# A change to a kernel

A Trainium2 kernel in raw Bass for eight cores. Each change is traced through the code before it is run; then its result is given, and at the end why.

## The inputs

From the reference program:

~~~python
kernel_name = 'mk_hybrid_d1_jaxref_1024_1b0abb'
~~~

The reference program's inputs, by name, type and shape, before any split over the cores:

~~~text
L0_attn_a_x: float32 [8, 2048, 1024]
L0_attn_a_Wq: float32 [1024, 1024]
L0_attn_a_Wk: float32 [1024, 1024]
L0_attn_a_Wv: float32 [1024, 1024]
L0_attn_a_Wo: float32 [1024, 1024]
L0_attn_a_bo: float32 [1024]
L0_attn_a_lambda_q1: float32 [64]
L0_attn_a_lambda_k1: float32 [64]
L0_attn_a_lambda_q2: float32 [64]
L0_attn_a_lambda_k2: float32 [64]
L0_attn_a_delta_gain: float32 [8]
L0_attn_a_cos_head_delta: float32 [8]
L0_attn_a_cos_logit_scale_raw: float32 []
L0_attn_a_subln_weight: float32 [128]
L0_attn_b_W_qkv: float32 [1024, 3072]
L0_attn_b_W_o: float32 [1024, 1024]
L0_ffn_kernel: float32 [1024, 1024]
L0_ffn_bias: float32 [1024]
L0_ffn_a: float32 [1024, 16]
L0_ffn_b: float32 [16, 1024]
~~~

## The kernel

This version passes the check below. Parts that the changes do not touch are left out, as marked.

~~~python
import contextlib
import math
from functools import partial
import numpy as np
import concourse.bass as bass
import concourse.mybir as mybir
from concourse.bass_utils import run_bass_kernel_spmd
F32 = mybir.dt.float32
BF16 = mybir.dt.bfloat16
AX = mybir.AxisListType.X
OP = mybir.AluOpType
AF = mybir.ActivationFunctionType
N_CORES = 8
T = 2048
D = 1024
NCH = 8
QT = 512
NQT = T // QT
HA = 8
# ... lines 20 to 27 left out
MAGIC = 12582912.0
QA = 256
NKS = 8
# ... lines 31 to 41 left out
NUA = NQT * 2 * HA
NSA = NUA * NKS
def ap_of(t, offset, dims):
    return bass.AP(t.tensor if isinstance(t, bass.AP) else t, offset, dims)
# ... lines 46 to 68 left out
def order_one():
    seq, norms = [], []
# ... lines 71 to 93 left out
    for pair in range(2):
        two = (2 * pair, 2 * pair + 1)
        todo = [(t, hf, tb) for t in two for hf in range(2) for tb in range(4)]
        def next_v():
# ... lines 98 to 101 left out
            if pair == 1:
                seq.append(("quant",))
        for t in two:
            for h in range(HA):
                qk("q", t, h)
                if pair == 0 and t == 0:
                    seq.extend(second[h])
                if pair == 1:
                    seq.append(("quant",))
        for t in two:
            for h in range(HA):
                qk("k", t, h)
                if pair == 0:
                    seq.append((("stats", "apply")[h % 2], 8 + 4 * t + h // 2))
                if pair == 1:
                    seq.append(("quant",))
                if (pair == 0 and t == 1) or (pair == 1 and h % 2 == 1):
# ... lines 119 to 124 stand in the diff
        self.gens, self.calls, self.clock, self.credit, self.out = [], [], 0, 0.0, []
        self.n_ln = NTB
        self.group_bank, self.n_lora = [], 0
        self.banks = []
# ... lines 129 to 134 left out
    def put(self, *label):
        self.out.append(label)
    def later(self, steps, fn):
        self.calls.append((self.clock + steps, fn))
    def vector(self, steps, cost, *label, then=None):
        self.later(steps, lambda: self.dve.append((cost, label, then)))
# ... lines 141 to 144 left out
        for _, fn in due:
# ... lines 146 to 163 left out
        name, before = self.banks.pop(0)
# ... lines 165 to 169 left out
        for hf in range(2):
# ... lines 171 to 213 left out
    def ffn(self, b, second, stat):
# ... lines 215 to 229 left out
        for hf in range(2):
            j = self.take_bank()
            self.f_at[stage, b, hf] = j
            for c in range(NCH):
                self.put("f_mm", b, hf, c, j)
                yield 1
            self.put("f_end", b, hf, j)
# ... lines 237 to 243 left out
    def added(self, b, hf, j, stat):
        self.freed.add(j)
        if hf and stat:
            self.put_later(1, "x2_st", b)
        elif hf:
# ... lines 249 to 262 stand in the diff
        if n == 0:
            self.put("xload", 2)
            self.put("xload", 3)
        for b in two:
            yield from self.out_proj(b, True)
        if last:
            self.put("wq_load", len(self.group_bank) - 1)
        if two[1] == 11:
            self.put("wk_load", len(self.group_bank) - 1)
        for b in two:
            yield from self.ffn(b, "a2", True)
    def keep(self, b, i):
        self.put("xn3_st" if b // 4 == 2 else "xs_turn", b, i)
        self.kept.add(b)
    def project(self, groups, first):
        for g in range(first, first + len(groups)):
# ... lines 279 to 284 left out
            if groups[g - first][0] == "v":
                self.made.add(groups[g - first])
# ... lines 287 to 291 left out
        for b in range(4):
            self.put("xload", b)
    def close(self, g, groups, first):
        e = groups[g - first]
        self.put("p_end", g)
        self.made.add(e)
        if e == ("k", NQT - 1, HA - 1):
            self.put("wo_load", g)
    def after_b(self, t):
        four = range(4 * t, 4 * t + 4)
        for b in four:
# ... lines 303 to 311 stand in the diff
    def values(t):
        return [("v", t, hf, tb) for hf in range(2) for tb in range(4)]
    ahead = heads("k", 0) + heads("k", 1) + values(0) + heads("q", 0) + heads("q", 1)
# ... lines 315 to 322 left out
def plan_background(blocks):
    p = Pace()
    work = {}
    def step(key, rate, cap, room=ANY):
# ... lines 327 to 333 stand in the diff
        if u >= 0 and s % NKS == 6 and u % HA == HA - 1 and u < NUA - 1:
            p.gens.append(p.after_a(u // HA))
    ahead, behind = project_order()
# ... lines 337 to 339 left out
    for g in range(len(ahead)):
        if g == LAST_PAIR:
            p.gens.append(p.after_a(NTB // 2 - 1))
        step(("k", g), 6, 6)
    n = 0
    while p.gens or p.calls or p.dve:
# ... lines 346 to 351 left out
    p.gens = [p.project(behind, len(ahead))]
# ... lines 353 to 368 left out
    while p.gens or p.calls or p.dve:
        step(("end_b", n), 1e9, 1e9)
        n += 1
    return p, work
def build_program():
# ... lines 374 to 376 left out
    di = {}
    def dram_in(name, shape):
        di[name] = nc.dram_tensor(name, list(shape), F32, kind="ExternalInput").ap()
# ... lines 380 to 391 stand in the diff
        dram_in(w, (128, 128))
    d_out = nc.dram_tensor("out", [T, D], F32, kind="ExternalOutput").ap()
    d_x2t = nc.dram_tensor("x2", [T, D], F32, kind="Internal").ap()
    d_xn3 = nc.dram_tensor("xn3", [T, D], BF16, kind="Internal").ap()
    d_amax = nc.dram_tensor("amax", [128], F32, kind="Internal").ap()
    def sem(name):
        return base.enter_context(nc.semaphore(name))
    def sems(name, n):
        return [sem(f"{name}{i}") for i in range(n)]
    def sb(name, shape, dtype, stack=None):
        return (stack or base).enter_context(nc.sbuf_tensor(name, list(shape), dtype))
    def ps(name, stack, cols=QT):
        return stack.enter_context(nc.psum_tensor(name, [128, cols], F32))
    K = sb("K", (128, HA, T), BF16)
    V = sb("V", (128, 16, HB * VB), BF16)
    Q = sb("Q", (128, HA, T), BF16)
    wq = sb("wq", (128, NCH, D), BF16)
    x = sb("x", (128, 4, D), F32)
    xn = [sb(f"xn{i}", (128, NCH, QT), BF16) for i in range(2)]
# ... lines 411 to 417 stand in the diff
    qscale = sb("qscale", (128, 2), F32)
    am = sb("am", (128, 160), F32)
    st = sb("st", (128, NTB, 18), F32)
    nident = sb("nident", (128, 128), BF16)
# ... lines 422 to 427 stand in the diff
    blk = sb("c_blk", (128, 128), BF16, s1)
    ident = sb("c_ident", (128, 128), BF16, s1)
    sc = sb("sc", (128, 400), F32, s1)
# ... lines 431 to 439 left out
    Wo = sb("Wo", (128, NCH, D), BF16, s2)
    fbb = sb("fbb", (128, D), BF16, s2)
    sel = sb("sel", (128, 128), BF16, s2)
    wkb0 = sb("wkb0", (128, NCH, D // 2), BF16, s2)
    lora = [sb(f"lora{i}", (128, 128), BF16, s2) for i in range(2)]
# ... lines 445 to 475 left out
    xm = [ap_of(xn[1][:, :, :], xn[1][:, :, :].offset + 1024 * i,
# ... lines 477 to 502 left out
    seq1, norms, n_grp1 = order_one()
    blocks = [(t, c, j) for t in range(NQT) for c in range(HB // 2) for j in range(4 * t + 4)]
    NB = len(blocks)
    pace, work = plan_background(blocks)
# ... lines 507 to 532 left out
    def ln_rows(second, b):
        if second == "a2":
            return xm[b % 2]
        if second == "a3":
            return xm[2 + b % 2]
        return xb2[b % 4]
    d_x, d_w = sems("d_x", 4), sems("d_w", 6)
    d_c, d_sc, d_fa, d_fk, d_am = (sem(n) for n in ("d_c", "d_sc", "d_fa", "d_fk", "d_am"))
    d_nid, d_tri, d_wo = sem("d_nid"), sem("d_tri"), sem("d_wo")
    d_t1, d_yn, d_xt, d_x3 = sems("d_t1", 4), sems("d_yn", 4), sems("d_xt", 4), sems("d_x3", 4)
    d_x2, d_xs, d_yb, d_xb, d_out_s = (sems(n, 4) for n in ("d_x2", "d_xs", "d_yb", "d_xb", "d_out"))
    consts, ln_ag, ln_rs, ln_ap = (sem(n) for n in ("consts", "ln_ag", "ln_rs", "ln_ap"))
    turn_a, turn_v, t_act, t_ve = (sem(n) for n in ("turn_a", "turn_v", "t_act", "t_ve"))
# ... lines 546 to 552 stand in the diff
    yev, zz_po, rms_v, yt_po = (sem(n) for n in ("yev", "zz_po", "rms_v", "yt_po"))
    bg_mm, bg_ev = sem("bg_mm"), sem("bg_ev")
    g3, qb_a, p_ev, ro_w, ro_po = (sem(n) for n in ("g3", "qb_a", "p_ev", "ro_w", "ro_po"))
    pm3, d_perm, d_cs, d_qp = sem("pm3"), sem("d_perm"), sems("d_cs", 4), sems("d_qp", QB_RING)
    def qp_landed(n):
        return 64 * len(range(n, n_pm - 1, -QB_RING))
    vone, wo_po = sem("vone"), sem("wo_po")
    b_s, b_e, b_m, b_y, b_n, b_yt = (sem(n) for n in ("b_s", "b_e", "b_m", "b_y", "b_n", "b_yt"))
    def x_landed(b, stage):
        return 16 * (b // 4 + 1) + {"one": 0, "a": 64, "b": 128}[stage]
    def tensor_program(pe):
        def wait_turned(t):
# ... lines 565 to 567 left out
            else:
                for i in range(4):
                    pe.wait_ge(d_t1[i], 16 * (t - 1))
# ... lines 571 to 573 left out
        for e in seq1:
# ... lines 575 to 585 left out
            elif e[0] == "grp":
                _, kind, g, t, p, q = e
                if g >= 4:
                    pe.wait_ge(evac, g - 3)
# ... lines 590 to 604 left out
            elif e[0] == "norm":
                n = e[1]
                pe.wait_ge(sq, n + 1)
                if n >= 2:
                    pe.wait_ge(lnd, n - 1)
                pe.matmul(pss[n % 2][:, :], blk[:, :], sqb[n % 2][:, :], start=True,
                          stop=True).then_inc(ss, 1)
        def background(label):
# ... lines 613 to 621 left out
            def wait_bank():
                if before == "tanh":
                    pe.wait_ge(s_g, NSA)
# ... lines 625 to 630 left out
            if kind == "o_mm":
                _, b, hf, c, _ = label
                if c == 0:
                    if hf == 0:
# ... lines 635 to 639 left out
                        else:
                            if b == 0:
                                pe.wait_ge(wo_v, 8)
# ... lines 643 to 648 left out
                else:
                    lhs, rhs = Q[:, c, 128 * b:128 * (b + 1)], Wo[:, c, 512 * hf:512 * (hf + 1)]
                m = pe.matmul(bank, lhs, rhs, start=c == 0, stop=c == NCH - 1 and bool(second))
                if c == NCH - 1 and second:
                    m.then_inc(bg_mm, 1)
            elif kind == "o_bias":
# ... lines 655 to 661 stand in the diff
                _, b, c, _ = label
                if c == 0:
                    if b == 0 and not second:
                        pe.wait_ge(qz, 8)
# ... lines 666 to 674 left out
            elif kind == "f_mm":
                _, b, hf, c, _ = label
# ... lines 677 to 680 left out
            else:
                _, b, hf, _ = label
# ... lines 683 to 705 left out
        def step_d(s):
            u = s // NKS
            h, _ = qa_unit(u)
            if s:
                pe.wait_ge(s_g, s)
            if s % NKS == 0:
                pe.wait_ge(qn, u + 1)
            for jj in range(2):
                j = 2 * (s % NKS) + jj
                m = pe.matmul(pD[:, QA * jj:QA * (jj + 1)], K[:, h, 128 * j:128 * (j + 1)],
                              Qn[u % 2], start=True, stop=True)
            m.then_inc(s_d, 1)
        def step_y(s):
            u, k = s // NKS, s % NKS
            h, _ = qa_unit(u)
# ... lines 721 to 723 left out
            for jj in range(2):
                for sg in range(2):
                    for b in range(2):
                        m = pe.matmul(pY[sg][:, VA * b:VA * (b + 1)],
                                      E[s % E_RING][:, sg, jj, 128 * b:128 * (b + 1)],
                                      V[:, 2 * k + jj, VA * h:VA * (h + 1)],
                                      start=k == 0 and jj == 0 and b == 0,
# ... lines 731 to 736 stand in the diff
        for s in range(-3, NSA + NKS):
            u, k = (s - NKS) // NKS, s % NKS
            fresh = u >= 0 and k == 1
            if 0 <= s - 1 < NSA and not fresh:
                step_y(s - 1)
# ... lines 742 to 748 stand in the diff
            if 0 <= s + 1 < NSA and on_pe(s + 1):
                step_a(s + 1)
            if fresh:
                if s - 1 < NSA:
                    step_y(s - 1)
            else:
                for label in work.get(("a", s), ()):
                    background(label)
        def project(g, c0, c1):
            e = groups2[g]
            kind, t = e[0], e[1]
            if c0 == 0:
                if g < 4:
                    pe.wait_ge(s_e, NSA)
# ... lines 763 to 853 left out
        pe.wait_ge(ro_w, qk_no["q", 0, HA - 1] + 1)
# ... lines 855 to 865 left out
        for i in range(n_late["end_b"]):
            for label in work["end_b", i]:
                background(label)
    def vector_program(ve):
        own = [0]
        def mark(inst):
            inst.then_inc(v_own, 1)
            own[0] += 1
        ve.memset(bass.AP(Vb.tensor, Vb.offset + 128, [list(Vb.ap[0]), [HB * VB, 16], [VA, HA]]), 1.0)
# ... lines 875 to 879 left out
        def ln_stats(b, hf):
            mark(ve.bn_stats(st[:, b, 6 * hf:6 * hf + 6], x[:, b % 4, 512 * hf:512 * (hf + 1)]))
        def ln_aggr(b):
# ... lines 883 to 888 stand in the diff
                ve.wait_ge(d_fk, 16 * (hf + 1))
                for i in range(4):
                    m = ve.reduce_max(am[:, 4 * hf + i:4 * hf + i + 1], x[:, i, :], AX,
                                      apply_absolute_value=True)
                    if hf == 0 and i == 3:
                        m.then_inc(qz_r, 1)
                    else:
# ... lines 896 to 906 stand in the diff
            ve.wait_ge(v_own, own[0])
            mark(ve.tensor_scalar(qscale[:, 0:1], am[:, 144:145], 1.0 / 7.0, None, OP.mult))
# ... lines 909 to 929 stand in the diff
            ve.wait_ge(d_sc, 32)
            mark(ve.tensor_tensor(sc[:, 0:64], sc[:, 0:64], sc[:, 64:128], OP.mult))
            mark(ve.tensor_tensor(sc[:, 128:192], sc[:, 128:192], sc[:, 192:256], OP.mult))
            mark(ve.reduce_sum(sc[:, 272:273], sc[:, 256:264], AX))
            ve.wait_ge(v_own, own[0])
            mark(ve.reduce_sum(sc[:, 270:271], sc[:, 0:64], AX))
            mark(ve.reduce_sum(sc[:, 271:272], sc[:, 128:192], AX))
            mark(ve.tensor_scalar(sc[:, 272:273], sc[:, 272:273], 1.0 / HA, None, OP.mult))
            mark(ve.tensor_scalar(gsw[64:128, 0:HA], gsw[64:128, 0:HA], -1.0, None, OP.mult))
            mark(ve.tensor_scalar(gsw[:, HA:HA + 1], gsw[:, HA:HA + 1],
                                  (1.0 - LAMBDA_INIT) * math.sqrt(128.0), None, OP.mult))
            ve.wait_ge(v_own, own[0])
            ve.tensor_scalar(sc[:, 280:288], sc[:, 256:264], sc[:, 272:273], None,
                             OP.subtract).then_inc(sc_v, 1)
        def scalars_second():
            ve.wait_ge(sc_a, 1)
            mark(ve.scalar_tensor_tensor(lam[:, :], sc[:, 290:291], LAMBDA_INIT, sc[:, 291:292], OP.add,
# ... lines 947 to 949 left out
            ve.wait_ge(v_own, own[0])
            mark(ve.reciprocal(sc[:, 311:312], sc[:, 310:311]))
            ve.wait_ge(v_own, own[0])
            mark(ve.tensor_scalar(sc[:, 311:312], sc[:, 311:312], COS_MAX, None, OP.mult))
            ve.wait_ge(v_own, own[0])
            mark(ve.tensor_scalar(cvec[:, :], sc[:, 312:320], sc[:, 311:312], None, OP.mult))
            ve.wait_ge(v_own, own[0])
            mark(ve.tensor_scalar(c1e6[:, :], cvec[:, :], 1.0 / COS_EPS, None, OP.mult))
            ve.tensor_scalar(lam[:, :], lam[:, :], -1.0, None, OP.mult).then_inc(sc_v, 1)
        for e in seq1:
# ... lines 960 to 965 left out
            elif e[0] == "apply":
# ... lines 967 to 975 left out
                ve.tensor_scalar(wq[:, b % 8, :], x[:, b % 4, :], st[:, b, 12:13], st[:, b, 14:15],
                                 OP.subtract, OP.mult).then_inc(ln_ap, 1)
            elif e[0] == "turn":
                b = e[1]
                ve.wait_ge(turn_v, b + 1)
                ve.tensor_copy(xn[b // 4 % 2][:, 4:8, 128 * (b % 4):128 * (b % 4 + 1)],
# ... lines 982 to 984 left out
            elif e[0] == "quant":
                next(quant, None)
            elif e[0] == "norm":
                n = e[1]
                kind, g, t, h = norms[n]
                ve.wait_ge(rs, n + 1)
                dst, cap = (Q, c1e6[:, h:h + 1]) if kind == "q" else (K, 1.0 / COS_EPS)
                ve.scalar_tensor_tensor(dst[:, h, QT * t:QT * (t + 1)], rn[n % 2][:, :], cap,
                                        pqk[g % 4][:, :], OP.min, OP.mult).then_inc(evac, 1)
            elif e[0] == "vout":
                _, g, t, hf, tb = e
                ve.wait_ge(grp, g + 1)
# ... lines 997 to 1034 stand in the diff
            elif kind == "p_end":
                turn_sines(label[1])
            elif kind in ("o_add", "o_stat", "l_cp", "f_add", "f_stat"):
                b, j = label[1], label[-1]
                bank = bank_of[pace.group_bank[j][0]]
                stage = "b" if in_b[0] else "a"
                if kind in ("o_add", "f_add"):
                    cols = slice(512 * label[2], 512 * (label[2] + 1))
                    ve.wait_ge(bg_mm, j + 1)
                    if kind == "o_add":
                        if label[2] == 0:
                            ve.wait_ge(d_x[b % 4], x_landed(b, stage))
                        ve.tensor_tensor(x[:, b % 4, cols], bank, x[:, b % 4, cols],
                                         OP.add).then_inc(bg_ev, 1)
                    else:
                        ve.scalar_tensor_tensor(x[:, b % 4, cols], bank, qscale[:, 0:1],
                                                x[:, b % 4, cols], OP.mult, OP.add).then_inc(bg_ev, 1)
                elif kind == "l_cp":
                    k, _ = l_at[stage, b]
                    ve.wait_ge(bg_mm, j + 1)
                    ve.tensor_copy(lora[k % 2][0:16, :], bank[0:16, 0:128]).then_inc(bg_ev, 1)
# ... lines 1056 to 1060 left out
            elif kind == "ln_av":
                _, b, i, second = label
# ... lines 1063 to 1071 left out
                ve.tensor_scalar(ln_rows(second, b), x[:, b % 4, :], st[:, b, 12:13], st[:, b, 15:16],
                                 OP.subtract, OP.mult).then_inc(ln_ap, 1)
        def step_s(s):
# ... lines 1075 to 1079 left out
            m = ve.tensor_tensor(sx[:, 0, :], pL[2 * (s % 2)][:, :], gt[:, :], OP.add)
            if not on_pe(s):
                m = ve.tensor_tensor(sx[:, 1, :], pL[2 * (s % 2) + 1][:, :], gt[:, :], OP.subtract)
# ... lines 1083 to 1086 left out
                if u >= 2:
                    ve.wait_ge(yt_po, u - 1)
            ve.tensor_copy(Yt[u % 2][:, sg, :], pY[sg][:, 0:2 * VA]).then_inc(yev, 1)
        def y_rms(u):
# ... lines 1091 to 1098 stand in the diff
                y_out(u, 1)
            if 0 <= s + 1 < NSA:
                step_s(s + 1)
            for label in work.get(("a", s), ()):
# ... lines 1103 to 1107 left out
        def project(g):
# ... lines 1109 to 1126 left out
            ve.tensor_tensor(t1_of(n, t), split(bank2(g), 2), split(cosb[t], 2), OP.mult).then_inc(p_ev, 1)
        def turn_sines(g):
# ... lines 1129 to 1140 left out
            ve.tensor_tensor(t2_of(n, t), split(turned(g), 2), split(sinb[t], 2), OP.mult).then_inc(ro_w, 1)
        ve.wait_ge(s_y, NSA)
# ... lines 1143 to 1155 left out
        def mask(s):
# ... lines 1157 to 1160 left out
            ve.tensor_tensor(e[:, :, q0:q0 + 128], e[:, :, q0:q0 + 128], rows_bc(tri[:, :], 2),
                             OP.mult).then_inc(b_m, 1)
        def norm_b(i, s):
# ... lines 1164 to 1166 left out
            for k in range(2):
                y = pYb[k][:, 0:4 * VB]
                mark(ve.reciprocal(rb[i % 2][:, 4 * k:4 * k + 4], every(y, 64, VB, 4)))
                ve.wait_ge(v_own, own[0])
                ve.tensor_tensor(split(flat(ytb[i % 3][:, 2 * k:2 * k + 2, :]), 4),
                                 bass.AP(y.tensor, y.offset, [list(y.ap[0]), [VB, 4], [1, 64]]),
                                 cols_bc(rb[i % 2][:, 4 * k:4 * k + 4], 64), OP.mult).then_inc(b_n, 1)
# ... lines 1174 to 1185 left out
    def scalar_program(ac):
        ac.wait_ge(consts, 1)
        ac.preload_act_table_set("exp_and_others")
        for e in seq1:
# ... lines 1190 to 1204 left out
            elif e[0] == "grp" and e[1] != "v":
                _, kind, g, t, h, n = e
# ... lines 1207 to 1210 left out
            elif e[0] == "norm":
                n = e[1]
                kind, g, t, h = norms[n]
                ac.wait_ge(ss, n + 1)
                if n >= 2:
                    ac.wait_ge(evac, norms[n - 2][1] + 1)
                ac.activation(rn[n % 2][:, :], pss[n % 2][:, :], AF.Ln, bias=lntiny).then_inc(lnd, 1)
                ac.wait_ge(lnd, n + 1)
                if kind == "q":
                    ac.activation(rn[n % 2][:, :], rn[n % 2][:, :], AF.Exp, scale=-0.5,
# ... lines 1221 to 1228 stand in the diff
                ac.wait_ge(s_d, r + 1)
                if r >= G_RING:
                    ac.wait_ge(s_s, r - G_RING + 1)
# ... lines 1232 to 1259 left out
        ac.wait_ge(s_y, NSA)
# ... lines 1261 to 1278 left out
    def gpsimd_program(po):
        own = [0]
        def done(inst):
            inst.then_inc(p_own, 1)
            own[0] += 1
            po.wait_ge(p_own, own[0])
        po.dma_start(out=blk[:, :], in_=di["blk"]).then_inc(d_c, 16)
        po.dma_start(out=ident[:, :], in_=di["ident"]).then_inc(d_c, 16)
        def load_w(i, hf):
            n = ("WqT", "WkT", "WvT")[i]
            po.dma_start(out=W3[i][:, :, 512 * hf:512 * (hf + 1)],
                         in_=w_cols(di[n], 512 * hf, 512)).then_inc(d_w[2 * i + hf], 16)
        po.wait_ge(consts, 1)
        for e in seq1:
# ... lines 1293 to 1297 left out
            elif e == ("turn", 3):
# ... lines 1299 to 1302 left out
                po.dma_start(out=nident[:, :], in_=di["ident"]).then_inc(d_nid, 16)
            elif e[0] == "apply" and e[1] in BY_POOL:
# ... lines 1305 to 1307 left out
                po.tensor_scalar(wq[:, b % 8, :], x[:, b % 4, :], st[:, b, 12:13], st[:, b, 14:15],
                                 OP.subtract, OP.mult).then_inc(ln_ap, 1)
# ... lines 1310 to 1315 left out
        def make_qn(u):
# ... lines 1317 to 1319 left out
            po.tensor_tensor(Qn[u % 2], Q[:, h, qsl], col_bc(gs[:, h:h + 1], QA),
                             OP.mult).then_inc(qn, 1)
        def y_scale(u):
# ... lines 1323 to 1328 left out
            done(po.tensor_tensor(c[:, 4:6], r1, r1, OP.mult))
            po.tensor_tensor(c[:, 2:4], r1, c[:, 0:2], OP.mult)
            done(po.tensor_scalar(c[:, 4:6], c[:, 4:6], 128.0 * RMS_EPS, None, OP.mult))
            done(po.tensor_scalar(c[:, 2:4], c[:, 2:4], lam[:, 0:1], None, OP.mult))
            y1, y2 = (pair_of(y[:, sg, :]) for sg in range(2))
            done(po.tensor_tensor(z[:, :, :], y2, cols_bc(c[:, 2:4], 128), OP.mult))
            done(po.tensor_tensor(z[:, :, :], z[:, :, :], y1, OP.add))
            po.tensor_tensor(zz[:, :, :], z[:, :, :], z[:, :, :], OP.mult).then_inc(zz_po, 1)
        def y_rms(u):
            c = cu[u % 2]
            po.wait_ge(rms_v, u + 1)
            done(po.tensor_tensor(c[:, 6:8], c[:, 6:8], c[:, 4:6], OP.add))
            done(po.tensor_tensor(c[:, 8:10], c[:, 6:8], col_bc(mhalf, 2), OP.pow))
            if u >= 3:
                k, v = ring(4, u - 3)
# ... lines 1344 to 1352 stand in the diff
                po.tensor_tensor(st[:, b, 15:16], st[:, b, 14:15], mhalf, OP.pow).then_inc(ln_rs, 1)
            elif kind == "ln_ap":
                _, b, i, second = label
# ... lines 1356 to 1366 stand in the diff
                                 OP.subtract, OP.mult).then_inc(ln_ap, 1)
            elif kind == "wk_load":
                po.wait_ge(bg_mm, label[1] + 1)
                po.dma_start(out=q_tile(2), in_=w_cols(di["WkB"], 512, 512)).then_inc(d_w[3], 16)
            elif kind == "wo_load":
                po.wait_ge(g3, k3_last + 1)
                for hf in range(2):
                    po.dma_start(out=wo2[hf], in_=w_cols(di["WoB"], 512 * hf, 512)).then_inc(d_wo, 16)
            elif kind == "p_end":
                add(label[1])
            elif kind == "wq_load":
                po.wait_ge(bg_mm, label[1] + 1)
                for hf in range(2):
                    po.dma_start(out=Wo[:, :, 512 * hf:512 * (hf + 1)],
                                 in_=w_cols(di["WqB"], 512 * hf, 512)).then_inc(d_w[hf], 16)
# ... lines 1382 to 1392 stand in the diff
            if s == NSA:
                po.wait_ge(s_y, NSA)
                po.wait_ge(s_s, NSA)
                po.wait_ge(s_e, NSA)
                po.dma_start(out=perm[:, :], in_=di["perm"]).then_inc(d_perm, 16)
# ... lines 1398 to 1400 left out
            for label in work.get(("a", s), ()):
# ... lines 1402 to 1404 left out
            if s == NSA + 5:
                for hf in range(2):
                    po.dma_start(out=wvb[:, :, 512 * hf:512 * (hf + 1)],
                                 in_=w_cols(di["WvB"], 512 * hf, 512)).then_inc(d_w[4 + hf], 16)
            if s >= 0 and k == 5 and s // NKS + 2 < NUA:
                make_qn(s // NKS + 2)
        def add(g):
# ... lines 1412 to 1416 left out
            if e == ("q", 0, 0):
                for i in range(4):
                    po.wait_ge(d_yn[i], 16 * (NUA // 4))
                po.dma_start(out=tri[:, :], in_=di["tri"]).then_inc(d_tri, 16)
            po.wait_ge(ro_w, n + 1)
            dst = K[:, h, QT * t:QT * (t + 1)] if kind == "k" else Q2[t][:, h, :]
            po.tensor_tensor(split(dst, 2), t1_of(n, t), t2_of(n, t), OP.add).then_inc(ro_po, 1)
# ... lines 1424 to 1437 left out
        for s in range(-2, NB + 5):
            for label in work.get(("b", s), ()):
                background(label)
        for i in range(n_late["end_b"]):
            for label in work["end_b", i]:
                background(label)
    def sync_program(sy):
        def load_x(dram, b):
            sy.dma_start(out=x[:, b % 4, :], in_=rows_of(dram, b)).then_inc(d_x[b % 4], 16)
        for b in range(4):
            load_x(di["xN"], b)
        sy.dma_start(out=sc[:, 0:265], in_=di["small"]).then_inc(d_sc, 16)
        sy.dma_start(out=gsw[:, :], in_=di["gainw"]).then_inc(d_sc, 16)
        def load_fker(hf):
            sy.dma_start(out=x[:, :, :], in_=ap_of(di["fker"], 4 * hf * 128 * D,
                                                   [[D, 128], [128 * D, 4], [1, D]])).then_inc(d_fk, 16)
# ... lines 1454 to 1475 stand in the diff
                sy.wait_ge(ln_ap, e[1] + 1)
                if e[1] < 4:
                    sy.wait_ge(d_w[e[1] // 2], 16)
                load_x(di["xN"], e[1] + 4)
            elif e[0] == "dturn":
                _, b, g = e
# ... lines 1482 to 1485 left out
                if v > 16:
                    sy.wait_ge(d_t1[k], v - 16)
                sy.dma_start(out=xn[t % 2][:, :, 128 * tb:128 * (tb + 1)], in_=wq[:, b % 8, :],
                             transpose=True).then_inc(d_t1[k], 16)
            elif e[0] == "quant":
                next(quant, None)
        def prepare():
            sy.wait_ge(qz, 8)
            for hf in range(2):
                if hf:
# ... lines 1496 to 1524 stand in the diff
                    if b >= 4:
                        sy.wait_ge(d_out_s[b % 4], 16 * (b // 4))
                    else:
                        sy.wait_ge(ro_po, n_qk)
                        sy.wait_ge(d_x2[b], 64)
                    load_x(d_x2t, b)
                else:
# ... lines 1532 to 1534 left out
                    load_x(di["xN"], b)
# ... lines 1536 to 1573 left out
        def load_rope(t):
            for dst, name in ((cosb[t], "cosb"), (sinb[t], "sinbs")):
                sy.dma_start(out=dst, in_=ap_of(di[name], QT * t, [[T, 128], [1, QT]])).then_inc(d_cs[t], 16)
        for s in range(-3, NSA + NKS):
            u, k = (s - NKS) // NKS, s % NKS
            if s == NSA:
                sy.wait_ge(s_y, NSA)
# ... lines 1581 to 1648 left out
def _host_prep(inputs):
    f = np.float32
    def rows(w):
        return np.ascontiguousarray(w.reshape(NCH, 128, D))
    x = np.asarray(inputs["L0_attn_a_x"], f)
# ... lines 1654 to 1675 stand in the diff
    cos_ = np.cos(ang).T.astype(f)
    sin_ = np.sin(ang).T.astype(f)
    com["cosb"] = np.ascontiguousarray(np.tile(cos_, (4, 1)))
    sin_block = np.concatenate([-sin_, sin_], axis=0)
    com["sinbs"] = np.ascontiguousarray(np.tile(sin_block, (2, 1)))
    com["tri"] = np.ascontiguousarray(np.triu(np.ones((128, 128), f)))
    idx = np.arange(128)
    pm = np.zeros((128, 128), f)
    pm[idx ^ 32, idx] = 1.0
    com["perm"] = pm
    com["ident"] = np.ascontiguousarray(np.eye(128, dtype=f))
    com["blk"] = (idx[:, None] // 64 == idx[None, :] // 64).astype(f)
    in_maps = []
    for i in range(N_CORES):
        m = dict(com)
        m["xN"] = np.ascontiguousarray(x[i])
# ... lines 1692 to 1702 left out
~~~

## The check

Each version is built for the chip and then run in the instruction-level simulator with its race detector on. The run must end, and the outputs must be finite and agree with the reference within bounds. A version can fail by a data race, a semaphore race, a deadlock, NaN or inf, wrong values, a read of memory that it has not written, or a refusal by the build. The simulator fills memory that was never written with NaN and refuses most reads of bytes that still belong to an earlier tile.

## Change 1, to the kernel above

~~~diff
--- before.py
+++ after.py
@@ -119,6 +119,8 @@
                     next_v()
         while todo:
             next_v()
+            if pair == 0:
+                seq.append(("quant",))
     return seq, norms, g
 class Pace:
     def __init__(self):
@@ -249,14 +251,6 @@
             self.put_later(1, "out_st", b)
             if b + 4 < NTB:
                 self.put_later(1, "xload", b + 4)
-    def quant(self, pieces):
-        for _ in range(pieces):
-            self.put("quant")
-            yield 0
-    def prepare(self, pieces):
-        for _ in range(pieces):
-            self.put("prep")
-            yield 0
     def after_a(self, n):
         last = n == NTB // 2 - 1
         two = (2 * n, 2 * n + 1)
@@ -303,9 +297,7 @@
             yield from self.out_proj(b, False)
         for b in four:
             yield from self.ffn(b, "b2", False)
-QUANT_PIECES = 71
-PREP_PIECES = 34
-QUANT_EARLY = 48
+PREP_STEPS = range(-2, 62, 4)
 def project_order():
     def heads(kind, t):
         return [(kind, t, h) for h in range(HA)]
@@ -327,7 +319,8 @@
         p.out = work.setdefault(key, [])
         p.step(rate, cap, room)
     p.banks = [("pB", None)]
-    p.gens = [p.quant(QUANT_PIECES - QUANT_EARLY), p.prepare(PREP_PIECES)]
+    for s in PREP_STEPS:
+        work["a", s] = [("prep",)]
     for s in range(NSA + NKS):
         step(("a", s), *PACE_A[s % 2], ROOM_A[s % NKS])
         u = (s - NKS) // NKS
@@ -380,12 +373,10 @@
     dram_in("xN", (T, D))
     for w in ("WqT", "WkT", "WvT", "WoT", "WqB", "WkB", "WvB", "WoB", "fker"):
         dram_in(w, (NCH, 128, D))
-    dram_in("bo", (D,))
     dram_in("small", (128, 265))
-    dram_in("gainw", (128, HA + 1))
-    dram_in("fbias", (D,))
+    dram_in("gainw", (128, HA + 4))
+    dram_in("rows", (128, D))
     dram_in("fa", (NCH, 128, 16))
-    dram_in("fb", (16, D))
     dram_in("cosb", (128, T))
     dram_in("sinbs", (128, T))
     for w in ("tri", "perm", "blk", "ident"):
@@ -411,7 +402,8 @@
     fab = sb("fab", (128, NCH, 16), BF16)
     cst = sb("cst", (128, 8), F32)
     lam = sb("lam", (128, 1), F32)
-    gsw = sb("gsw", (128, HA + 1), F32)
+    gsw = sb("gsw", (128, HA + 4), F32)
+    rowsc = sb("rowsc", (128, 1), F32)
     cvec = sb("cvec", (128, HA), F32)
     lnc = sb("lnc", (128, HA), F32)
     c1e6 = sb("c1e6", (128, HA), F32)
@@ -422,6 +414,7 @@
     Qn2 = sb("Qn", (128, 4, 128), BF16)
     Qn = [flat(Qn2[:, 2 * i:2 * i + 2, :]) for i in range(2)]
     gs, wsc = gsw[:, 0:HA], gsw[:, HA:HA + 1]
+    scaled, unscaled, low = (gsw[:, HA + 1 + i:HA + 2 + i] for i in range(3))
     lneps, lntiny, mhalf, shiftb, mone = (cst[:, i:i + 1] for i in range(5))
     s1 = contextlib.ExitStack()
     W3 = [sb(f"w3_{n}", (128, NCH, D), BF16, s1) for n in "qkv"]
@@ -546,7 +539,7 @@
     grp, evac, sq, ss, lnd, rs = (sem(n) for n in ("grp", "evac", "sq", "ss", "lnd", "rs"))
     sc_v, sc_a, lnc_a = sem("sc_v"), sem("sc_a"), sem("lnc_a")
     v_own, p_own = sem("v_own"), sem("p_own")
-    qz, qz_r = sem("qz"), sem("qz_r")
+    qz, qz_r, qz_v = sem("qz"), sem("qz_r"), sem("qz_v")
     nid_v, z_po, wo_v, rows_v = (sem(n) for n in ("nid_v", "z_po", "wo_v", "rows_v"))
     qn, s_d, s_g, s_l, s_s, s_a, s_p, s_e, s_y = (
         sem(n) for n in ("qn", "s_d", "s_g", "s_l", "s_s", "s_a", "s_p", "s_e", "s_y"))
@@ -655,7 +648,7 @@
                 _, b, hf, _ = label
                 if b == 0 and hf == 0:
                     pe.wait_ge(z_po, 1)
-                    pe.wait_ge(d_fk, 160)
+                    pe.wait_ge(rows_v, 1)
                 pe.matmul(bank, sel[:, :], fbb[:, 512 * hf:512 * (hf + 1)], start=False,
                           stop=True).then_inc(bg_mm, 1)
             elif kind == "l_mm":
@@ -731,6 +724,9 @@
                                       stop=k == NKS - 1 and jj == 1, skip_group_check=True)
             m.then_inc(s_y, 1)
         in_b = [0]
+        pe.wait_ge(lnd, len(norms))
+        pe.wait_ge(evac, norms[-1][1] + 1)
+        step_d(0)
         pe.wait_ge(evac, n_grp1)
         pe.wait_ge(d_fa, 16)
         pe.wait_ge(nid_v, 1)
@@ -742,7 +738,7 @@
             if fresh:
                 for label in work.get(("a", s), ()):
                     background(label)
-            if 0 <= s + 3 < NSA:
+            if 0 < s + 3 < NSA:
                 step_d(s + 3)
             if 0 <= s + 2 < NSA:
                 step_l(s + 2)
@@ -883,6 +879,8 @@
             ve.wait_ge(v_own, own[0])
             ve.bn_aggr(st[:, b, 12:14], st[:, b, 0:12]).then_inc(ln_ag, 1)
         def quantize():
+            ve.wait_ge(d_nid, 16)
+            ve.tensor_scalar(nident[:, :], nident[:, :], -1.0, None, OP.mult).then_inc(nid_v, 1)
             for _ in range(8):
                 yield
             for hf in range(2):
@@ -896,11 +894,11 @@
                         mark(m)
                     yield
                 if hf == 0:
-                    for _ in range(10):
+                    for _ in range(6):
                         yield
             ve.wait_ge(v_own, own[0])
             ve.reduce_max(am[:, 8:9], am[:, 0:8], AX).then_inc(qz_r, 1)
-            for _ in range(11):
+            for _ in range(9):
                 yield
             ve.wait_ge(d_am, 32)
             mark(ve.reduce_max(am[:, 144:145], am[:, 16:144], AX))
@@ -909,21 +907,18 @@
             ve.wait_ge(v_own, own[0])
             mark(ve.reciprocal(qscale[:, 1:2], qscale[:, 0:1]))
             ve.wait_ge(v_own, own[0])
+            mark(ve.scalar_tensor_tensor(rowsc[:, :], scaled, qscale[:, 1:2], unscaled, OP.mult, OP.add))
             for hf in (1, 0):
                 if hf == 0:
-                    for _ in range(10):
+                    for _ in range(6):
                         yield
                     ve.wait_ge(d_fk, 48)
                 for i in range(4):
                     mark(ve.tensor_scalar(x[:, i, :], x[:, i, :], qscale[:, 1:2], MAGIC, OP.mult, OP.add))
                     yield
                     ve.wait_ge(v_own, own[0])
-                    mark(ve.tensor_scalar(x[:, i, :], x[:, i, :], MAGIC, 7.0, OP.subtract, OP.min))
-                    yield
-                    ve.wait_ge(v_own, own[0])
-                    b = 8 + 4 * hf + i
-                    ve.wait_ge(d_t1[b % 4], 16 * ((b - 8) // 4 + 1))
-                    ve.tensor_scalar(wq[:, 4 * hf + i, :], x[:, i, :], -8.0, None, OP.max).then_inc(qz, 1)
+                    ve.tensor_scalar(x[:, i, :], x[:, i, :], MAGIC, 7.0, OP.subtract,
+                                     OP.min).then_inc(qz_v, 1)
                     yield
         quant = quantize()
         def scalars_first():
@@ -997,38 +992,19 @@
                 ve.tensor_copy(heads_of_v(4 * t + tb, VA, 128, 4 * hf, 4),
                                split(pqk[g % 4][:, :], 4)).then_inc(evac, 1)
         def prepare():
-            for hf in range(2):
-                for _ in range(8):
-                    yield
-                ve.wait_ge(d_fk, 64 + 16 * hf)
-                for i in range(4):
-                    ve.tensor_scalar(Wo[:, 4 * hf + i, :], x[:, i, :], wsc, None,
-                                     OP.mult).then_inc(wo_v, 1)
-                    yield
-            for _ in range(5):
+            for _ in range(13):
                 yield
-            ve.wait_ge(d_fk, 144)
-            ve.wait_ge(z_po, 1)
-            ve.tensor_scalar(fbb[0:16, :], x[0:16, 0, :], qscale[0:16, 1:2], None, OP.mult)
-            yield
-            ve.tensor_scalar(fbb[32:33, :], x[32:33, 0, :], qscale[32:33, 1:2], None, OP.mult)
-            mark(ve.tensor_scalar(x[64:65, 0, :], x[64:65, 0, :], qscale[64:65, 1:2], None, OP.mult))
-            mark(ve.tensor_copy(fbb[96:97, :], x[96:97, 1, :]))
+            ve.wait_ge(d_fk, 96)
+            mark(ve.tensor_scalar(xm[0], x[:, 0, :], rowsc[:, :], low, OP.mult, OP.mult))
             yield
             ve.wait_ge(v_own, own[0])
-            mark(ve.tensor_copy(fbb[64:65, :], x[64:65, 0, :]))
-            mark(ve.tensor_tensor(xn[1][96:97, 0:2, :], x[96:97, 1, :], fbb[96:97, :], OP.subtract))
-            yield
-            ve.wait_ge(v_own, own[0])
-            ve.tensor_tensor(fbb[64:65, :], x[64:65, 0, :], fbb[64:65, :], OP.subtract).then_inc(rows_v, 1)
-            yield
+            ve.scalar_tensor_tensor(fbb[:, :], x[:, 0, :], rowsc[:, :], xm[0], OP.mult,
+                                    OP.subtract).then_inc(rows_v, 1)
             yield
         prep = prepare()
         def background(label):
             kind = label[0]
-            if kind == "quant":
-                next(quant, None)
-            elif kind == "prep":
+            if kind == "prep":
                 next(prep, None)
             elif kind == "p_ev":
                 project(label[1])
@@ -1091,8 +1067,6 @@
             ve.wait_ge(zz_po, u + 1)
             ve.reduce_sum(cu[u % 2][:, 6:8], zz[:, :, :], AX).then_inc(rms_v, 1)
         in_b = [0]
-        ve.wait_ge(d_nid, 16)
-        ve.tensor_scalar(nident[:, :], nident[:, :], -1.0, None, OP.mult).then_inc(nid_v, 1)
         for s in range(-3, NSA + NKS):
             u, k = (s - NKS) // NKS, s % NKS
             if u >= 0 and k == 1:
@@ -1221,8 +1195,8 @@
                                   bias=lnc[:, h:h + 1]).then_inc(rs, 1)
                 else:
                     ac.activation(rn[n % 2][:, :], rn[n % 2][:, :], AF.Exp, scale=-0.5).then_inc(rs, 1)
+        ac.preload_act_table_set("exp_and_others")
         ac.wait_ge(evac, n_grp1)
-        ac.preload_act_table_set("exp_and_others")
         for s in range(-3, NSA):
             r = s + 2
             if 0 <= r < NSA:
@@ -1344,9 +1318,28 @@
                 po.wait_ge(d_yn[k], v)
             po.tensor_tensor(yt[u % 3][:, :, :], z[:, :, :], cols_bc(c[:, 8:10], 128),
                              OP.mult).then_inc(yt_po, 1)
+        def clip(n):
+            hf, i = (1, 0)[n // 4], n % 4
+            po.wait_ge(qz_v, n + 1)
+            po.wait_ge(d_t1[i], 16 * (hf + 1))
+            po.tensor_scalar(wq[:, 4 * hf + i, :], x[:, i, :], -8.0, None, OP.max).then_inc(qz, 1)
+        def prepare():
+            yield
+            for hf in range(2):
+                if hf:
+                    yield
+                    yield
+                po.wait_ge(d_fk, 64 + 16 * hf)
+                for i in range(4):
+                    po.tensor_scalar(Wo[:, 4 * hf + i, :], x[:, i, :], wsc, None,
+                                     OP.mult).then_inc(wo_v, 1)
+                    yield
+        prep = prepare()
         def background(label):
             kind = label[0]
-            if kind == "ln_sc":
+            if kind == "prep":
+                next(prep, None)
+            elif kind == "ln_sc":
                 _, b, i = label
                 po.wait_ge(ln_ag, i + 1)
                 done(po.tensor_scalar(st[:, b, 14:15], st[:, b, 13:14], LN_EPS, None, OP.add))
@@ -1356,11 +1349,11 @@
                 po.wait_ge(ln_rs, i + 1)
                 if second == "a2":
                     if b < 2:
-                        po.wait_ge(d_fk, 160)
+                        po.wait_ge(rows_v, 1)
                     else:
                         po.wait_ge(d_xt[(b - 2) % 4], 16 * ((b - 2) // 4 + 1))
                 elif b < 2:
-                    po.wait_ge(d_fk, 160)
+                    po.wait_ge(rows_v, 1)
                 else:
                     po.wait_ge(d_x3[(b - 2) % 4], 16 * ((b - 2) // 4 + 1))
                 po.tensor_scalar(ln_rows(second, b), x[:, b % 4, :], st[:, b, 12:13], st[:, b, 15:16],
@@ -1382,11 +1375,14 @@
         po.wait_ge(evac, 3)
         make_qn(0)
         make_qn(1)
+        for n in range(8):
+            clip(n)
         po.wait_ge(evac, n_grp1)
         for ap, val in ((lora[0][0:96, :], 1.0), (lora[0][96:128, :], 0.0), (lora[1][0:96, :], 1.0),
-                        (lora[1][96:128, :], 0.0), (sel[0:96, :], 0.0), (sel[96:128, :], 1.0)):
+                        (lora[1][96:128, :], 0.0), (sel[0:96, :], 0.0)):
             done(po.memset(ap, val))
-        po.memset(fbb[:, :], 0.0).then_inc(z_po, 1)
+        po.memset(sel[96:128, :], 1.0).then_inc(z_po, 1)
+        po.wait_ge(z_po, 1)
         po.dma_start(out=wkb0[:, :, :], in_=w_cols(di["WkB"], 0, 512)).then_inc(d_w[2], 16)
         for s in range(-3, NSA + NKS):
             u, k = (s - NKS) // NKS, s % NKS
@@ -1454,22 +1450,19 @@
         def quantize():
             sy.wait_ge(ln_ap, NTB)
             load_fker(0)
-            for _ in range(12):
+            for _ in range(9):
                 yield
             sy.wait_ge(qz_r, 1)
             load_fker(1)
-            for _ in range(14):
-                yield
+            yield
             sy.wait_ge(qz_r, 2)
             sy.dma_start(out=d_amax, in_=am[:, 8:9]).then_inc(d_am, 16)
             sy.wait_ge(d_am, 16)
             sy.dma_start(out=am[:, 16:144], in_=ap_of(d_amax, 0, [[0, 128], [1, 128]])).then_inc(d_am, 16)
-            for _ in range(23):
-                yield
+            yield
             sy.wait_ge(qz, 4)
             load_fker(0)
-            for _ in range(22):
-                yield
+            yield
         quant = quantize()
         for e in seq1:
             if e[0] == "apply" and e[1] + 4 < NTB:
@@ -1496,29 +1489,21 @@
                     sy.wait_ge(wo_v, 4)
                 sy.dma_start(out=x[:, :, :], in_=ap_of(di["WoT"], 4 * hf * 128 * D,
                                                        [[D, 128], [128 * D, 4], [1, D]])).then_inc(d_fk, 16)
-                for _ in range(12):
+                for _ in range(5 + hf):
                     yield
             sy.wait_ge(wo_v, 8)
-            sy.dma_start(out=x[0:16, 0, :], in_=di["fb"]).then_inc(d_fk, 16)
-            for r in (32, 64):
-                sy.dma_start(out=x[r:r + 1, 0, :], in_=ap_of(di["fbias"], 0, [[D, 1], [1, D]])
-                             ).then_inc(d_fk, 16)
-            sy.dma_start(out=x[96:97, 1, :], in_=ap_of(di["bo"], 0, [[D, 1], [1, D]])).then_inc(d_fk, 16)
-            for _ in range(8):
+            sy.dma_start(out=x[:, 0, :], in_=di["rows"]).then_inc(d_fk, 16)
+            load_x(di["xN"], 1)
+            for _ in range(4):
                 yield
             sy.wait_ge(rows_v, 1)
-            sy.dma_start(out=fbb[97:98, :], in_=xm[0][96:97, :]).then_inc(d_fk, 16)
-            yield
             load_x(di["xN"], 0)
-            load_x(di["xN"], 1)
             yield
         prep = prepare()
         in_b = [0]
         def background(label):
             kind, b = label[0], label[1] if len(label) > 1 else None
-            if kind == "quant":
-                next(quant, None)
-            elif kind == "prep":
+            if kind == "prep":
                 next(prep, None)
             elif kind == "xload":
                 if in_b[0]:
@@ -1654,22 +1639,26 @@
     com = {}
     for k, n in (("WqT", "Wq"), ("WkT", "Wk"), ("WvT", "Wv"), ("WoT", "Wo")):
         com[k] = rows(np.asarray(inputs["L0_attn_a_" + n], f).T)
-    com["bo"] = np.asarray(inputs["L0_attn_a_bo"], f)
     small = [np.asarray(inputs["L0_attn_a_" + n], f).reshape(-1)
              for n in ("lambda_q1", "lambda_k1", "lambda_q2", "lambda_k2", "cos_head_delta",
                        "cos_logit_scale_raw")]
     com["small"] = np.ascontiguousarray(np.tile(np.concatenate(small), (128, 1)))
     gain = np.tile(np.asarray(inputs["L0_attn_a_delta_gain"], f), (128, 1))
     wsub = np.asarray(inputs["L0_attn_a_subln_weight"], f).reshape(128, 1)
-    com["gainw"] = np.ascontiguousarray(np.concatenate([gain, wsub], axis=1))
+    part = np.arange(128)[:, None]
+    masks = [(m).astype(f) for m in (part < 96, part >= 96, (part == 64) | (part == 97))]
+    com["gainw"] = np.ascontiguousarray(np.concatenate([gain, wsub] + masks, axis=1))
+    rows_ = np.zeros((128, D), f)
+    rows_[0:16] = np.asarray(inputs["L0_ffn_b"], f)
+    rows_[[32, 64]] = np.asarray(inputs["L0_ffn_bias"], f)
+    rows_[[96, 97]] = np.asarray(inputs["L0_attn_a_bo"], f)
+    com["rows"] = rows_
     wqkv = np.asarray(inputs["L0_attn_b_W_qkv"], f)
     for i, k in enumerate(("WqB", "WkB", "WvB")):
         com[k] = rows(wqkv[:, D * i:D * (i + 1)])
     com["WoB"] = rows(np.asarray(inputs["L0_attn_b_W_o"], f))
     com["fker"] = rows(np.asarray(inputs["L0_ffn_kernel"], f))
-    com["fbias"] = np.asarray(inputs["L0_ffn_bias"], f)
     com["fa"] = np.ascontiguousarray(np.asarray(inputs["L0_ffn_a"], f).reshape(8, 128, 16))
-    com["fb"] = np.asarray(inputs["L0_ffn_b"], f)
     half = 32
     theta = 1.0 / (10000.0 ** (np.arange(half, dtype=np.float64) / half))
     ang = np.arange(T, dtype=np.float64)[:, None] * theta[None, :]
~~~

### Trace

**Step 1. Hunks in order.**
- `order_one`: eight extra `("quant",)` entries in the pair 0 `while todo` loop.
- `Pace`: `quant` and `prepare` generators go. `PREP_STEPS = range(-2, 62, 4)` seeds `work["a", s]`.
- DRAM inputs: `bo`, `fbias`, `fb` go; `rows` (128, D) comes; `gainw` widens to 12 columns.
- SBUF: `gsw` 12 columns, new `rowsc`; slices `scaled`, `unscaled`, `low`. New semaphore `qz_v`.
- PE: bias wait becomes `rows_v`; `step_d(0)` moves ahead of the `evac, n_grp1` wait.
- Vector: `nident` negation moves into `quantize`; the third quantize op goes to Pool; `prepare` shrinks to two full-tile ops.
- ACT: table preload before its `evac` wait.
- Pool: `clip`, `prepare` (Wo scaling), waits on `rows_v`; the `fbb` memset goes.
- Sync: shorter yields, one `rows` load, x loads 1 and 0.
- Host: masks and `rows_`.

**Step 2. How many quant entries exist?** Pair 0 has 16 values; `pair == 0 and t == 1` takes 8 of them, so the `while` loop emits 8 quants. Pair 1 emits 16 (q) + 16 (k) + 16 (v) = 48. The total is 56.
Vector `quantize`: calls 1-8 idle (call 1 negates `nident`), 9-12 reduce half 0, 13-18 idle, 19-22 reduce half 1, 23 makes the maximum, 23-31 yield, 32-39 do hf=1 in two ops for each i, 40-45 idle, 46-53 do hf=0. Fifty-three calls fit in 56, so no piece is lost.
Sync: call 1 loads half 0, call 10 half 1, call 11 the amax trip, call 12 waits `qz` 4 and reloads half 0.

**Step 3. Can these generators deadlock?** Sync call 12 is the fourth quant of pair 1 and blocks until Pool has done clips 0-3. Those need `qz_v` 4 (Vector calls 33-39) and `d_t1[i]` 32, the transposes of blocks 12-15.
Vector call 32 needs `d_am` 32, issued at Sync call 11, so it does not need call 12. Vector call 46 needs `d_fk` 48, issued after clips 0-3.
Pool reaches the clips after its seq1 loop, `po.wait_ge(evac, 3)` and two `make_qn`; `po.wait_ge(evac, n_grp1)` stands after the clips. No cycle appears here.
The one open item is where `dturn` for t=3 sits. All applies 8-15 lie in pair 0's k loop, before the `while`. The emitting lines are left out; if the t=3 turns came after the fourth pair 1 quant, Sync would lock. Their target `xn[1]` is released by the t=1 values at the end of pair 0, and nothing printed puts them later.

**Step 4. Are the x buffers ordered across Vector, Pool and DMA?** Vector's second op does `.then_inc(qz_v, 1)`, in the order hf=1 i=0..3, hf=0 i=0..3. `clip(n)` uses `(1, 0)[n // 4]`, the same order, and waits `qz_v` n+1. Only four x slots exist, so the reload must follow clips 0-3: `sy.wait_ge(qz, 4)` closes it. The WoT load follows `qz` 8.
The clip destination `wq[:, 4*hf+i]` held block 8+4hf+i, transposed out at `d_t1[i]` 16*(hf+1): 32 for t=3, 16 for t=2. That equals the old formula.

**Step 5. d_fk totals.** Three fker loads give 48, WoT 64 and 80, `rows` 96. Vector waits 96; Pool waits 64 and 80. The printed waits on 160 and 144 are all replaced.

**Step 6. Prep counts.** Sixteen steps: s = -2, 2, ..., 58.
- Sync: call 1 WoT half 0, call 6 half 1 after `wo_v` 4, call 12 `rows` after `wo_v` 8, call 16 `x` block 0 after `rows_v`.
- Pool: call 1 idle, 2-5 half 0, 6-7 idle, 8-11 half 1.
- Vector: 13 idle, call 14 `xm[0]`, call 15 `fbb` and `rows_v`.

Four waits are each met by an earlier call: 6 by Pool's 5, 12 by 11, 14 by Sync's 12, 16 by Vector's 15. The last call lands on the sixteenth entry exactly. `work.setdefault` keeps the seeded list and appends to it. The first `after_a` starts at u=7, s=70, past 58. Other engines already met `("prep",)` labels in the earlier code.

**Step 7. Overlaid tiles.** `Wo`, `fbb`, `sel`, `lora` overlay stage one. Pool writes Wo after `evac, n_grp1`. Vector's `fbb` write no longer waits `z_po`, but `d_fk` 96 follows `wo_v` 8, which Pool issues after `po.wait_ge(z_po, 1)`. The lora memsets precede Vector's copies by the same chain. `xm[0]` lies in `xn[1]`; Vector has by then evacuated every stage one group, so PE's reads are complete. `fbb` is written whole, so no unwritten row reaches PE.

**Step 8. Do the row values match?** `rowsc` is 1/scale below partition 96 and 1 from 96 up. `xm[0]` is the bf16 value times `low`, nonzero at rows 64 and 97. `fbb = x*rowsc - xm[0]` gives the high part at 0-15, 32, 96, the residual at 64 and 97, zero elsewhere: the old layout. `rowsc` precedes its reader by `v_own`. `gsw` was loaded behind `d_sc` 32, which Vector waited on; Pool's read of `wsc` follows Vector through `qz_v` and `qz`. Host columns: 8 + 1 + 3 = 12.

**Step 9. Operand rules.** The Trainium skill's Vector engine page requires two pointer scalars in one instruction to share a dtype; `rowsc` and `low` are both F32. The two SBUF inputs of the new ops all start at partition 0, so the cross-quadrant hang does not arise. Pool touches no PSUM. The SBUF tensors' own sizes grow by 16 bytes per partition.

**Step 10. The early step_d(0).** It reads K head 0 and `Qn[0]`. K is covered by `evac, norms[-1][1] + 1`, Qn by `qn` 1, which Pool raises before any clip. `0 < s + 3` drops the second s=0 call, so `s_d` stays one per step.
It writes `pD` while Vector may still read value groups from `pqk`; the skill's PSUM page says a shared bank would collide. The bank layout is left out. The added `pe.wait_ge(lnd, len(norms))` covers ACT's reads of `pss`, should `pD` lie over a `pss` bank. No printed line puts it over `pqk`.

**Step 11. Remaining places.** `sel`'s last memset carries `z_po`, with earlier ones behind `done`. `nident` is negated after `d_nid` 16, whose DMA Pool issues at turn 3. x block 1 loads after `wo_v` 8, block 0 after `rows_v`. ACT's preload stays after all its norms.

**Step 12. Forecast.** No printed line yields a fault. The riskiest new access is `step_d(0)` into `pD`, closed as far as shown by the `lnd` and `evac` waits; next is Sync's `qz` 4 wait inside seq1. Both rest partly on unseen lines. A pass is expected, with a PSUM race as the main alternative and a deadlock after it.

Verdict before the run: it passes the check (chance of passing: 77 in 100).

### Result

The version passed the check. It also gave the right result on a Trainium2 chip.

## Why change 1 passed

A near version failed with a data race:

~~~text
RaceCondition: Serialization hazard (Pool instruction with Q7 core 0 writing SBUF partitions 96-111 then Pool instruction with Q7 core 6 writing SBUF partitions 96-111): the earlier instruction is Pool instruction #64 and engine Pool is only synchronized with Pool instructions through #63 when the current instruction issues; two Q7 cores both reading, or both writing, the same 16 SBUF partitions at the same time can corrupt data and hang the Pool engine (seen on trn2 hardware). Make the Pool engine wait for the earlier instruction's completion before it issues the current one.
Earlier instruction:
[cut]
~~~

From that version to this one:

~~~diff
--- before.py
+++ after.py
@@ -1383,4 +1383,5 @@
             done(po.memset(ap, val))
         po.memset(sel[96:128, :], 1.0).then_inc(z_po, 1)
+        po.wait_ge(z_po, 1)
         po.dma_start(out=wkb0[:, :, :], in_=w_cols(di["WkB"], 0, 512)).then_inc(d_w[2], 16)
         for s in range(-3, NSA + NKS):
~~~

The place where the near version broke is the end of Pool's memset list. In the code before the change, `(sel[96:128, :], 1.0)` stood inside the loop, so `done(...)` made Pool wait for it, and the full-height `fbb` memset came last. The change drops that memset and moves `po.memset(sel[96:128, :], 1.0).then_inc(z_po, 1)` outside `done`.

In a Pool compute instruction the Q7 cores count from the operand's start partition (a settled fact, matching the message). This memset starts at 96, so core 0 writes partitions 96-111. In an operand that starts at 0 and spans 128 partitions, core 6 writes them. The Trainium skill's GPSIMD page says consecutive Pool instructions are no barrier between cores.

The added `po.wait_ge(z_po, 1)` holds Pool until the memset completes. Without it, the near version's message has core 0 of Pool instruction #64 writing 96-111, then core 6, with Pool synchronized through #63. The versions differ only in that wait, which only this memset satisfies, and the other memsets that start at 96 are inside `done`, so #64 is this memset; #63 is likely the `sel[0:96, :]` one. The later instruction is cut; it is likely the first `Wo` scaling, at s = 2, whose `d_fk` wait does not cover Pool's own memset.

The trace in hindsight. The forecast was right. Recounted: 56 quant entries against 53 Vector calls, `d_fk` 96, 16 prep steps ending at s = 58, and 16 more bytes in the tensors' own sizes per partition all hold. Step 7 comes nearest: it quotes `po.wait_ge(z_po,1)`, but as a link to Vector's `fbb` write. No step asks which Q7 core writes partitions 96-111, though step 11 notes the last memset lies outside `done`; so the access that broke the near version was not examined. Steps 3 and 10 rested on left-out lines. The simulator pass leaves no deadlock at Sync's `qz` 4 wait and no reported conflict of `pD` with `pqk`; the chip run gave the right result.

To carry over. When Pool work is reordered or a memset is taken out of a waiting wrapper, compare the start partitions of the Pool operands: where different starts put different Q7 cores on the same 16 partitions, both reading or both writing, check that Pool waits for the earlier instruction's completion.
